# A change to a kernel

A Trainium2 kernel in raw Bass. Each change is traced through the code before it is run; then its result is given, and at the end why.

## The inputs

From the reference program:

~~~python
kernel_name = 'mk_macaron_d1_jaxref_r4_7d5bcb'
_drawn_inputs = setup_inputs
def setup_inputs(seed: int=0):
    np.random.seed(seed)
    _w = jnp.asarray
    def _L0_attn_setup():
        import jax, jax.numpy as jnp
        import numpy as np
        LOCAL_RADIUS = 127
        TOKENS_PER_BLOCK = 16
        NEG = -1000000000.0
        def _concat_3_blocks(x):
            p = jnp.pad(x, [(0, 0), (1, 1), (0, 0), (0, 0), (0, 0)])
            return jnp.concatenate([p[:, :-2], p[:, 1:-1], p[:, 2:]], axis=2)
        def _softmax_with_extra_logit(x, axis=-1):
            m = jnp.maximum(jax.lax.stop_gradient(x.max(axis, keepdims=True)), 0)
            unnorm = jnp.exp(x - m)
            denom = unnorm.sum(axis, keepdims=True) + jnp.exp(-m)
            return unnorm / denom
        key = jax.random.key(seed)
        ks = jax.random.split(key, 5)
        B, L, D, H, dh = (2, 1024, 256, 16, 64)
        return {'x': jax.random.normal(ks[0], (B, L, D), jnp.float32), 'Wq': jax.random.normal(ks[1], (D, H, dh), jnp.float32) * 0.02, 'Wk': jax.random.normal(ks[2], (D, H, dh), jnp.float32) * 0.02, 'Wv': jax.random.normal(ks[3], (D, H, dh), jnp.float32) * 0.02, 'Wo': jax.random.normal(ks[4], (H, dh, D), jnp.float32) * 0.02}
    _L0_attn_in = _L0_attn_setup()
    def _L0_ffn_setup():
        import jax, jax.numpy as jnp
        import numpy as np
        EPS = 1e-08
        def _ternary_linear(x, w):
            alpha = jnp.mean(jnp.abs(w))
            w_t = jnp.sign(w) * (jnp.abs(w) > 0.5 * alpha).astype(w.dtype)
            w_q = w + jax.lax.stop_gradient(w_t - w)
            d = x.shape[-1]
            rms = jnp.sqrt(jnp.sum(x * x, axis=-1, keepdims=True)) / jnp.sqrt(jnp.asarray(d, x.dtype))
            x_norm = x / (rms + EPS)
            return jnp.einsum('bsd,fd->bsf', x_norm, w_q)
        key = jax.random.key(seed)
        k1, k2, k3 = jax.random.split(key, 3)
        d_model, d_ff = (256, 1024)
        B, S = (4, 1024)
        x = jax.random.normal(k1, (B, S, d_model), dtype=jnp.float32)
        w_up = jax.random.normal(k2, (d_ff, d_model), dtype=jnp.float32) * 0.02
        w_down = jax.random.normal(k3, (d_model, d_ff), dtype=jnp.float32) * 0.02
        return {'x': x, 'w_up': w_up, 'w_down': w_down}
    _L0_ffn_in = _L0_ffn_setup()
    _d = {'L0_attn_x': _L0_attn_in['x'], 'L0_attn_Wq': _L0_attn_in['Wq'], 'L0_attn_Wk': _L0_attn_in['Wk'], 'L0_attn_Wv': _L0_attn_in['Wv'], 'L0_attn_Wo': _L0_attn_in['Wo'], 'L0_ffn_w_up': _L0_ffn_in['w_up'], 'L0_ffn_w_down': _L0_ffn_in['w_down']}
    _x0 = _d['L0_attn_x']
    _d['L0_attn_x'] = jax.random.normal(jax.random.fold_in(jax.random.key(seed), 1), (4, 2048, 256), dtype=_x0.dtype)
    del _x0
    return _d
def setup_inputs(seed=0):
    import zlib
    import numpy as np
    out = dict(_drawn_inputs(seed))
    spreads = {}
    factors = {'L0_attn_Wq': 2.959, 'L0_attn_Wk': 3.139}
    for name, (base, spread) in spreads.items():
        noise = np.random.default_rng([zlib.crc32(name.encode()), seed]).standard_normal(out[name].shape)
        drawn = base * np.exp(spread * noise) if base else spread * noise
        out[name] = jnp.asarray(drawn.astype(out[name].dtype))
    for name, factor in factors.items():
        out[name] = (out[name] * factor).astype(out[name].dtype)
    return out
~~~

## The kernel

This version passes the check below. Parts that the changes do not touch are left out, as marked.

~~~python
import concourse.bass as bass
import numpy as np
from concourse import mybir
from contextlib import ExitStack
F32 = mybir.dt.float32
F16 = mybir.dt.float16
BF16 = mybir.dt.bfloat16
I32 = mybir.dt.int32
U16 = mybir.dt.uint16
ALU = mybir.AluOpType
ACT = mybir.ActivationFunctionType
AX_X = mybir.AxisListType.X
# ... lines 13 to 15 left out
P = 128
# ... lines 17 to 20 left out
H, DH = 16, 64
HD = H * DH
NPAIR = H // 2
BATCH, SEQ = 4, 2048
NBLK = BATCH * SEQ // P
BLK_PER_BATCH = SEQ // P
TB = 4
TOK = TB * P
NTILE = NBLK // TB
GROUP = 16
GPB = P // GROUP
LN_EPS = 1e-5
RMS_EPS = 1e-8
NEG = -1.0e30
# ... lines 35 to 40 stand in the diff
        def sb(name, shape, dt):
            return ctx.enter_context(nc.sbuf_tensor(name, shape, dt))
        self.x = sb("x_resident", [P, FRONT + NBLK + BEHIND, D], F32)
        self.w_up = sb("w_up_ternary_T", [P, KD, FF], F16)
        self.w_down = sb("w_down_ternary_T", [P, NF, D], F16)
# ... lines 46 to 52 stand in the diff
        self.qk_scale = sb("qk_scale", [P, 1], F32)
        self.neg_qk_scale = sb("neg_qk_scale", [P, 1], F32)
        self.vo_scale = sb("vo_scale", [P, 1], F32)
    def block(self, n):
# ... lines 57 to 59 left out
def prepare(nc, w, x_in, wq, wk, wv, wo, w_up, w_down):
    with ExitStack() as ctx:
        def sb(name, shape, dt):
            return ctx.enter_context(nc.sbuf_tensor(name, shape, dt))
        def sem(name):
            return ctx.enter_context(nc.semaphore(name))
# ... lines 66 to 79 left out
        turned = [ctx.enter_context(nc.psum_tensor(f"turned{i}", [P, 4, P], F16)) for i in range(2)]
# ... lines 81 to 83 left out
        pool_step, consts_ready = sem("pool_step"), sem("consts_ready")
# ... lines 85 to 89 left out
        block = ctx.enter_context(nc.Block())
        @block.sync
        def _(sp):
            sp.dma_start(raw_up[:], w_up.rearrange("(c p) d -> p c d", p=P)).then_inc(up_loaded, 16)
            sp.dma_start(raw_down[:], w_down.rearrange("(c p) f -> p c f", p=P)).then_inc(down_loaded, 16)
            for r, a, loaded in zip(raw, (wq, wk, wv), raw_loaded):
                sp.dma_start(r[:].rearrange("p (k n) -> p k n", k=KD),
                             a.rearrange("(k p) h e -> p k (h e)", p=P)).then_inc(loaded, 16)
            sp.dma_start(raw[3][:].rearrange("p (c n) -> p c n", c=NPAIR),
                         wo.rearrange("h e d -> (h e) d").rearrange("(c p) d -> p c d", p=P)
                         ).then_inc(raw_loaded[3], 16)
            first = PRELOADED * TB
            sp.dma_start(w.x[:, FRONT:FRONT + first], x_in.rearrange("b (n p) d -> p (b n) d", p=P)[:, 0:first, :]
                         ).then_inc(x_loaded, 16)
            sp.wait_ge(x_loaded, 16)
        @block.gpsimd
        def _(pool):
            for t in (w.ident32, w.ident16, w.mask):
                nc.gpsimd.memset(t[:], 0.0).then_inc(pool_step, 1)
            nc.gpsimd.memset(w.group16[:], 1.0).then_inc(pool_step, 1)
            pool.wait_ge(pool_step, 4)
            for t in (w.ident32, w.ident16):
                nc.gpsimd.affine_select(out=t[:], in_=t[:], compare_op=ALU.not_equal, fill=1.0, base=0,
                                        pattern=[[-1, P]], channel_multiplier=1).then_inc(consts_ready, 1)
            nc.gpsimd.affine_select(out=w.group16[:], in_=w.group16[:], compare_op=ALU.is_ge, fill=0.0,
                                    base=0, pattern=[[-GROUP, GPB]], channel_multiplier=1).then_inc(pool_step, 1)
            pool.wait_ge(pool_step, 5)
# ... lines 117 to 125 stand in the diff
            pool.wait_ge(wmax_ready, 4)
            nc.gpsimd.partition_all_reduce(wmax_all[:], wmax[:], P, RMAX).then_inc(wmax_everywhere, 1)
        @block.vector
        def _(dve):
# ... lines 130 to 144 left out
            nc.vector.tensor_scalar(thr[:], absum_all[:], 1.0 / (FF * D), 0.5, ALU.mult, ALU.mult).then_inc(dve_step, 1)
# ... lines 146 to 148 left out
            for n, (src, dst) in enumerate(((raw_up, tern_up), (raw_down, tern_down))):
# ... lines 150 to 152 left out
                nc.vector.scalar_tensor_tensor(out=flat_out, in0=flat_in, scalar=thr[:, n:n + 1], in1=positive[:],
                                               op0=ALU.is_gt, op1=ALU.subtract).then_inc(tern_ready, 1)
# ... lines 155 to 162 left out
            nc.vector.tensor_scalar(inv2[:].bitcast(I32), pow2[:].bitcast(I32), -1, 0x7F000000,
                                    ALU.mult, ALU.add).then_inc(inv2_ready, 1)
# ... lines 165 to 169 left out
            for n, dst in enumerate([*w.wqkv, w.wo]):
                flat = dst[:].rearrange("p s a b -> p s (a b)")
                dve.wait_ge(high_ready, n + 1)
                nc.vector.scalar_tensor_tensor(out=flat[:, LO], in0=raw[n][:], scalar=inv2[:, n:n + 1],
# ... lines 174 to 180 stand in the diff
                    pe.wait_ge(turn_copied, n - 1)
                for j in range(4):
                    m = (4 * n + j) % 16
                    if n < 4:
                        k, f = divmod(m, NF)
                        src = tern_up[:, f, k * P:(k + 1) * P]
                    else:
                        f, k = divmod(m, KD)
                        src = tern_down[:, k, f * P:(f + 1) * P]
                    last = nc.tensor.transpose(turned[n % 2][:, j, :], src, w.ident16[:])
                last.then_inc(turn_done, 1)
        @block.scalar
        def _(act):
            up = w.w_up[:].rearrange("p k f -> p (k f)")
            down = w.w_down[:].rearrange("p f d -> p (f d)")
            for n in range(8):
                act.wait_ge(turn_done, n + 1)
                dst = (up if n < 4 else down)[:, (n % 4) * 512:(n % 4 + 1) * 512]
                nc.scalar.activation(dst, turned[n % 2][:].rearrange("p a b -> p (a b)"),
                                     ACT.Copy).then_inc(turn_copied, 1)
            act.wait_ge(inv2_ready, 1)
            for n, dst in enumerate([*w.wqkv, w.wo]):
                nc.scalar.activation(dst[:, HI].rearrange("p a b -> p (a b)"), raw[n][:], ACT.Copy,
                                     scale=inv2[:, n:n + 1]).then_inc(high_ready, 1)
def ffn_phase(nc, w, x_in=None, out=None):
    first = x_in is not None
    tag = "a" if first else "c"
    with ExitStack() as ctx:
        def sb(name, shape, dt):
            return ctx.enter_context(nc.sbuf_tensor(f"{name}_{tag}", shape, dt))
        def psum(name, shape, dt=F32):
            return ctx.enter_context(nc.psum_tensor(f"{name}_{tag}", shape, dt))
        def sem(name):
            return ctx.enter_context(nc.semaphore(f"{name}_{tag}"))
# ... lines 215 to 249 left out
        turned, xhi_ready, xlo_ready = sem("turned"), sem("xhi_ready"), sem("xlo_ready")
# ... lines 251 to 257 left out
        def separate(eng):
            eng.sem_inc(passed, 1)
        block = ctx.enter_context(nc.Block())
        def tiles(eng, step):
# ... lines 262 to 271 left out
        def _(sp):
# ... lines 273 to 295 left out
        def _(pool):
# ... lines 297 to 337 left out
        def _(dve):
# ... lines 339 to 460 left out
            before = count["n"]
# ... lines 462 to 470 left out
        def _(pe):
# ... lines 472 to 541 left out
        def _(act):
# ... lines 543 to 548 left out
            def hidden(t, b, pair):
                for f in (2 * pair, 2 * pair + 1):
                    act.wait_ge(up_done, t * NF + f + 1)
                    if not known(t) or t >= 1:
                        act.wait_ge(hlo_ready, t * 4 - 4 + pair + 1)
                    nc.scalar.activation(h[:, f], h_ps[f % 2][:], ACT.Gelu).then_inc(gelu_done, 1)
                both = slice(2 * pair, 2 * pair + 2)
                act.wait_ge(gelu_done, t * NF + 2 * pair + 2)
                if not known(t) or t >= 2:
                    act.wait_ge(down_done, (t - 1) * TB)
                nc.scalar.activation(hs[HI][b][:, both], h[:, both], ACT.Copy).then_inc(hhi_ready, 1)
                if not known(t) or t >= 1:
                    act.wait_ge(half_summed if pair < 2 else sqsum_ready, t)
                nc.scalar.activation(hsq[:, both], h[:, both], ACT.Square).then_inc(sq_done, 1)
            def step(t, b):
                if known(t) and t == 0:
                    x_hi(0, 0)
                for pair in range(4):
# ... lines 567 to 570 left out
                    if pair == 1 and first and (not known(t) or t >= 2):
                        act.wait_ge(xn2_ready, (t - 1) * TB)
                        act.wait_ge(g_done, t - 1)
                        nc.scalar.activation(xn2s[HI][:], xn2[:], ACT.Copy).then_inc(xn2hi_ready, 1)
            tiles(act, step)
def attention_phase(nc, w):
# ... lines 577 to 593 stand in the diff
    SIDE = RING
# ... lines 595 to 601 stand in the diff
    PRE_ITEMS = len(PRE)
    with ExitStack() as ctx:
        def sb(name, shape, dt):
            return ctx.enter_context(nc.sbuf_tensor(name, shape, dt))
        def psum(name, shape, dt=F32):
            return ctx.enter_context(nc.psum_tensor(name, shape, dt))
        def sem(name):
            return ctx.enter_context(nc.semaphore(name))
# ... lines 610 to 614 left out
        xn = sb("b_x_normed", [P, D], F32)
        xt = [sb(f"b_xT{n}", [P, KD, 2, P], F16) for n in range(2)]
# ... lines 617 to 624 stand in the diff
        extra = sb("extra_logit", [P, 2, H], F32)
        denom = sb("denominator", [P, H // 2], F32)
# ... lines 627 to 634 stand in the diff
            def __init__(self, name, ahead=0):
                self.sem, self.ahead = sem(name), ahead
# ... lines 637 to 651 stand in the diff
        hi_done = sem("hi_done")
        lo_done = sem("lo_done")
        var_done, rstd_done, xn_done = sem("b_var_done"), sem("b_rstd_done"), sem("b_xn_done")
        dve_step, cleared, half_set = sem("b_dve_step"), sem("b_cleared"), sem("half_set")
        y_cleared = sem("y_cleared")
        passed = sem("b_passed")
        block = ctx.enter_context(nc.Block())
        def separate(eng):
            eng.sem_inc(passed, 1)
        class At:
            def __init__(self, b, i):
# ... lines 663 to 668 stand in the diff
                self.items = self.round * (NI * RING) + (sides + PRE_ITEMS)
                self.his = self.round * ((NI - 1) * RING) + (sides + PRE_ITEMS)
                self.orders = [PLAIN] * RING
                if self.first:
# ... lines 673 to 679 left out
            def item(self, j, kind):
                return self.items + self.offset(j, kind)
# ... lines 682 to 684 left out
            def before(self, j):
                return self.items + sum(len(o) for o in self.orders[:j])
            def place(self, j, kind):
# ... lines 688 to 693 left out
                before = sum(n >= len(prefix) for n in banked) if j >= 0 else -1
                return bank_of_item(len([k for k in PRE_ORDER if k not in TURNS]) + before), at - banked[-2]
        class End(At):
# ... lines 697 to 702 stand in the diff
            return item_ps[n % 2]
        def pre_bank(index):
            return y_ps[0] if PRE_ORDER[index] == XTR else \
                bank_of_item(sum(k not in TURNS for k in PRE_ORDER[:index]))
# ... lines 707 to 720 left out
        def due_late(at, u):
            return finished(at, RING - 1, H - 1) if at.last and u == U - 1 else []
        def batches(eng, body):
            with eng.Fori(0, BATCH) as b:
                body(At(b, 0), b)
# ... lines 726 to 754 stand in the diff
            pool.wait_ge(half_set, 1)
# ... lines 756 to 797 stand in the diff
                for k in tiles:
                    for m, (a, b) in enumerate(((HI, HI), (HI, LO), (LO, HI))):
                        last = nc.tensor.matmul(out, left(k, a), right(k, b), start=(k == 0 and m == 0),
                                                stop=(k == n - 1 and m == 2))
                return last
            def bank_free(index, gap):
                pe.wait_ge(lo_done, index - (gap - 1))
            def project(kind, bank, source, pieces=(0, 1)):
                c = int(kind in SECOND)
                if kind not in VALUES:
                    wt = w.wqkv[1 if kind in KEYS else 0]
                    for r in range(4):
                        if r // 2 in pieces:
                            cols = slice((4 * c + r) * P, (4 * c + r + 1) * P)
                            last = parts(bank[:, r * P:(r + 1) * P], lambda k, s: wt[:, s, k, cols], source,
                                         range(KD), KD)
                else:
                    cols = slice(512 * c, 512 * c + 512)
# ... lines 816 to 823 left out
            def turn_y(h, e):
                bank = y_ps[h]
                y_done.wait(pe, e)
# ... lines 827 to 829 left out
            def project_out(bank, turned_y, pieces=(0, 1, 2, 3)):
                if 2 in pieces:
                    pe.wait_ge(lo_done, turned_y + 1)
                per = NPAIR // 4
                last = parts(bank[:, 0:D], lambda k, s: yt[:, s, k, :], lambda k, s: w.wo[:, s, k, :],
                             range(per * pieces[0], per * (pieces[-1] + 1)), NPAIR)
                if 3 in pieces:
# ... lines 837 to 853 stand in the diff
                        n += 1
# ... lines 855 to 888 stand in the diff
            def side_source(b):
                return lambda k, s: w.g[:, k, s, bass.ts(b, P)]
            def block_item(at, b, j, kind, pieces):
                index = at.item(j, kind)
                bank, gap = at.place(j, kind)
                if kind == XTR:
                    y_done.wait(pe, at.halves + 2 * j - 1)
# ... lines 896 to 900 left out
                if kind == YT1:
                    pe.wait_ge(lo_done, at.item(j, XTR) + 1)
# ... lines 903 to 912 left out
                else:
                    if kind == K0 and 0 in pieces:
                        pe.wait_ge(lo_done, at.item(j, XTR) + 1)
                    project(kind, bank, block_source(j if kind in (K0, K1, V0) else j + 1), pieces)
            for index, (kind, n) in enumerate(PRE):
# ... lines 918 to 921 left out
                if len(earlier) > 1:
                    bank_free(index, index - earlier[-2])
                pe.wait_ge(lo_done, PRE.index((XTR, n)) + 1)
                project(kind, pre_bank(index), side_source(0) if kind in (SK0, SV0) else block_source(n))
# ... lines 926 to 934 stand in the diff
                    for kind, piece in PIECES[h]:
                        if kind not in TURNS:
                            block_item(at, b, j, kind, (piece,))
                    if h == XTR_SLOT:
                        block_item(at, b, j, XTR, (0,))
                    if side in (SK0, SV0, SV1):
                        block_item(at, b, j, side, (0, 1))
                    values(at, u - PV_LAG)
# ... lines 943 to 958 stand in the diff
            pe.wait_ge(lo_done, end.items)
            project_out(item_ps[0], end.items)
        def destination(kind, part, xt_parity, slot):
# ... lines 962 to 980 left out
        def _(act):
            def high(kind, index, bank, xt_parity, slot, waits=()):
                act.wait_ge(item_done, index + 1)
                for s, n in waits:
# ... lines 985 to 997 stand in the diff
                    return
                waits = []
                if kind in (Q0, Q1, K0, K1, SK1):
                    waits = [(scores_done.sem, at.heads + H * j + scores_done.ahead)]
                if kind == SK0:
                    waits = [(scores_done.sem, at.heads + H * j + H // 2 + scores_done.ahead)]
                if kind == V0:
                    waits = [(pv_done.sem, at.heads + H * j + pv_done.ahead)]
                if kind == SV0:
                    waits = [(pv_done.sem, at.heads + (H * j + H // 2) + pv_done.ahead)]
                if kind == SV1:
                    waits = [(pv_done.sem, at.heads + pv_done.ahead)]
                high(kind, at.item(j, kind), at.place(j, kind)[0], j % 2, ring_slot(j, kind), waits)
# ... lines 1011 to 1017 stand in the diff
                    eight = slice(h - 7, h + 1)
                    nc.scalar.activation(extra[:, j % 2, eight], bias[:, j % 2, eight],
# ... lines 1020 to 1037 stand in the diff
            count = {"base": 0, "n": 0}
            def mark(ins):
                count["n"] += 1
                ins.then_inc(dve_step, 1)
            def step_done():
                dve.wait_ge(dve_step, count["base"] + count["n"])
            def low(kind, hi_index, bank, xt_parity, slot):
                dve.wait_ge(hi_done, hi_index + 1)
# ... lines 1046 to 1056 stand in the diff
                                               in1=w.block(n), op0=ALU.mult, op1=ALU.add).then_inc(lo_done, 1)
            def moments(n):
                mark(nc.vector.bn_stats(stats[:], w.block(n)))
# ... lines 1060 to 1063 left out
            def add_eps():
                step_done()
                nc.vector.tensor_scalar(var_eps[:], mv[:, 1:2], LN_EPS, None, ALU.add).then_inc(var_done, 1)
# ... lines 1067 to 1070 left out
            def normalise_x(n, items_before):
# ... lines 1072 to 1074 left out
                nc.vector.tensor_scalar(xn[:], w.block(n), mv[:, 0:1], rstd[:], ALU.subtract,
                                        ALU.mult).then_inc(xn_done, 1)
            def denominators(at, v):
                j, h = divmod(v, H)
                eight = slice(h - 7, h + 1)
                extra_done.wait(dve, at.halves + 2 * j + half(v))
# ... lines 1081 to 1084 left out
            def normalise_y(at, v, items_before):
                step_done()
                pv_done.wait(dve, at.heads + v)
                dve.wait_ge(item_done, items_before)
                nc.vector.tensor_tensor(y[half(v)][:].rearrange("p (h e) -> p h e", h=8),
                                        y_ps[half(v)][:].rearrange("p (h e) -> p h e", h=8),
                                        rden[:].unsqueeze(2).broadcast_to([P, 8, DH]),
                                        ALU.mult).then_inc(y_done.sem, 1)
# ... lines 1093 to 1100 left out
            def item(at, j, kind):
                if kind == OUTP:
                    add_out(at.item(j, kind), at.blocks + j - 1, at.place(j, kind)[0])
                else:
                    low(kind, at.hi(j, kind), at.place(j, kind)[0], j % 2, ring_slot(j, kind))
            before = count["n"]
            PER_ROUND = RING * (2 + 2 * 2)
            def body(at, b):
# ... lines 1109 to 1131 stand in the diff
                        moments(at.blocks + j + 3)
                    if h == STATS_SLOT + 1:
                        mean_variance()
                        add_eps()
                    if h == NORM_SLOT:
                        normalise_x(at.blocks + j + 3, at.item(j, XTR) + 1)
                    if h in (1, 9):
                        denominators(at, u - 2)
                    if h in (2, 10):
                        invert_denominators()
                    if h in (3, 11):
                        normalise_y(at, u - 4, at.before(j))
# ... lines 1144 to 1158 stand in the diff
            low(YT1, end.his, y_ps[1], 0, 0)
            add_out(end.items + 1, NBLK - 1, item_ps[0])
_INS = ["L0_attn_x", "L0_attn_Wq", "L0_attn_Wk", "L0_attn_Wv", "L0_attn_Wo", "L0_ffn_w_up", "L0_ffn_w_down"]
# ... lines 1162 to 1181 left out
~~~

## The check

Each version is built for the chip and then run in the instruction-level simulator with its race detector on. The run must end, and the outputs must be finite and agree with the reference within bounds. A version can fail by a data race, a semaphore race, a deadlock, NaN or inf, wrong values, a read of memory that it has not written, or a refusal by the build. The simulator fills memory that was never written with NaN and refuses most reads of bytes that still belong to an earlier tile.

## Change 1, to the kernel above

~~~diff
--- before.py
+++ after.py
@@ -35,6 +35,7 @@
 FRONT, BEHIND = 1, 3
 HI, LO = 0, 1
 INNER, FIRST, LAST = 0, 1, 2
+LEFT, SIDE_TILE, OWN, RIGHT = range(4)
 PRELOADED = 2
 class Persistent:
     def __init__(self, nc, ctx):
@@ -46,7 +47,7 @@
         self.wqkv = [sb(f"w{n}_split", [P, 2, KD, HD], F16) for n in "qkv"]
         self.wo = sb("wo_split", [P, 2, NPAIR, D], F16)
         self.g = sb("side_sums_T", [P, KD, 2, (BATCH + 1) * P], F16)
-        self.mask = sb("mask", [P, 3, 3 * P], BF16)
+        self.mask = sb("mask", [P, 4 * P], BF16)
         self.ident32 = sb("ident32", [P, P], F32)
         self.ident16 = sb("ident16", [P, P], F16)
         self.group16 = sb("group_one_hot", [P, GPB], F16)
@@ -117,9 +118,9 @@
             nc.gpsimd.affine_select(out=w.group16[:], in_=w.group16[:], compare_op=ALU.is_ge, fill=0.0,
                                     base=GROUP - 1, pattern=[[GROUP, GPB]],
                                     channel_multiplier=-1).then_inc(consts_ready, 1)
-            for place, compare, sign in ((INNER, ALU.not_equal, 1), (FIRST, ALU.is_gt, 1), (LAST, ALU.is_gt, -1)):
-                outer = w.mask[:, place, 0:P]
-                nc.gpsimd.affine_select(out=outer, in_=outer, compare_op=compare, fill=NEG, base=0,
+            for tile, sign in ((LEFT, -1), (RIGHT, 1)):
+                outer = w.mask[:, tile * P:(tile + 1) * P]
+                nc.gpsimd.affine_select(out=outer, in_=outer, compare_op=ALU.is_gt, fill=NEG, base=0,
                                         pattern=[[-sign, P]], channel_multiplier=sign).then_inc(consts_ready, 1)
             pool.wait_ge(absum_ready, 2)
             nc.gpsimd.partition_all_reduce(absum_all[:], absum[:], P, RADD).then_inc(absum_everywhere, 1)
@@ -174,7 +175,7 @@
                                                in1=flat[:, HI], op0=ALU.mult, op1=ALU.subtract)
         @block.tensor
         def _(pe):
-            pe.wait_ge(consts_ready, 6)
+            pe.wait_ge(consts_ready, 5)
             for n in range(8):
                 pe.wait_ge(tern_ready, 1 + n // 4)
                 if n >= 2:
@@ -577,17 +578,17 @@
     V1, Q0, XTR, Q1, K0, YT1, K1, OUTP, YT0, V0 = PLAIN = range(10)
     SK0, SK1, SV0, SV1 = range(10, 14)
     FIRST_ORDER = [SK1, V1, Q0, XTR, Q1, SV1, K0, YT1, K1, OUTP, YT0, V0]
-    LAST_ORDER = [V1, Q0, XTR, Q1, K0, YT1, K1, OUTP, SK0, YT0, V0, SV0]
+    LAST_ORDER = [V1, Q0, XTR, Q1, K0, YT1, K1, SK0, OUTP, YT0, V0, SV0]
     PIECES = [[(V1, 0)], [(V1, 1)], [(Q0, 0)], [(Q0, 1)], [(XTR, 0), (Q1, 0)], [(Q1, 1)], [(K0, 0)], [(K0, 1)],
               [(YT1, 0), (K1, 0)], [(K1, 1)], [(OUTP, 0)], [(OUTP, 1)], [(OUTP, 2)], [(OUTP, 3)],
               [(YT0, 0), (V0, 0)], [(V0, 1)]]
     XTR_SLOT = 4
     FIRST_SIDE = {0: SK1, 5: SV1}
-    LAST_SIDE = {13: SK0, 15: SV0}
-    AFTER_SK0 = len(LAST_ORDER) - LAST_ORDER.index(SK0) - 1
+    LAST_SIDE = {9: SK0, 15: SV0}
     TURNS = (XTR, YT1, YT0)
     KEYS, QUERIES, VALUES = (K0, K1, SK0, SK1), (Q0, Q1), (V0, V1, SV0, SV1)
     SECOND = (K1, Q1, V1, SK1, SV1, YT1)
+    CLEARED = 1 + 4 + 4 + 1 + 3
     N_PIECES = {k: 1 if k in TURNS else 4 if k == OUTP else 2 for k in range(14)}
     NI = len(PLAIN)
     RING = 4
@@ -595,7 +596,8 @@
     U = RING * H
     ROUNDS = BLK_PER_BATCH // RING
     STATS_SLOT, NORM_SLOT = 12, 14
-    EXP_LAG, TURN_LAG, PV_LAG = 1, 2, 3
+    SCORE_AHEAD, EXP_AHEAD, SPLIT_AHEAD, TURN_AHEAD, PV_LAG = 4, 3, 2, 1, 3
+    NBUF = 4
     PRE = [(XTR, 0), (K0, 0), (K1, 0), (XTR, 1), (V0, 0), (V1, 0), (K0, 1), (K1, 1), (V0, 1), (Q0, 0), (Q1, 0),
            (SV0, 0), (SK0, 0)]
     PRE_ORDER = [kind for kind, _ in PRE]
@@ -617,8 +619,9 @@
         qs = sb("q_parts", [P, 2, 2, HD], F16)
         kr = sb("k_parts", [P, RING + 1, 2, HD], F16)
         vr = sb("v_parts", [P, RING + 1, 2, HD], F16)
-        probs = [sb(f"probs{n}", [P, 3 * P], F32) for n in range(2)]
-        pt = [sb(f"probsT{n}", [P, 2, 5 * P], F16) for n in range(2)]
+        probs = [sb(f"probs{n}", [P, 4 * P], F32) for n in range(NBUF)]
+        parts_of = [sb(f"probs_split{n}", [P, 2, 4 * P], F16) for n in range(NBUF)]
+        pt = [sb(f"probsT{n}", [P, 2 * 4, P], F16) for n in range(NBUF)]
         score_max = sb("score_max", [P, 2, H], F32)
         bias = sb("exp_bias", [P, 2, H], F32)
         sums = sb("prob_sums", [P, 2, H], F32)
@@ -627,8 +630,7 @@
         rden = sb("inv_denominator", [P, H // 2], F32)
         y = [sb(f"y{n}", [P, HD // 2], F32) for n in range(2)]
         yt = sb("yT_parts", [P, 2, NPAIR, P], F16)
-        score_ps = [psum(f"score_ps{n}", [P, 4 * P]) for n in range(2)]
-        turn_ps = [psum(f"turn_ps{n}", [P, 4 * P]) for n in range(2)]
+        score_ps = [psum(f"score_ps{n}", [P, 4 * P]) for n in range(NBUF)]
         y_ps = [psum(f"y_ps{n}", [P, HD // 2]) for n in range(2)]
         item_ps = [psum(f"item_ps{n}", [P, 4 * P]) for n in range(2)]
         class Events:
@@ -637,15 +639,13 @@
             def wait(self, eng, n):
                 eng.wait_ge(self.sem, n + 1 + self.ahead)
         scores_done = Events("scores_done", 1)
-        max_done = Events("max_done", 2)
-        bias_done = Events("bias_done", 1)
-        exp_done = Events("exp_done", 2)
-        turned = Events("b_turned", TURN_LAG)
-        pthi_done = Events("pthi_done", TURN_LAG)
-        ptlo_done = Events("ptlo_done", TURN_LAG + 2)
-        merged = Events("merged")
-        parted = Events("parted", TURN_LAG + 1)
+        max_done = Events("max_done")
+        bias_done = Events("bias_done")
+        exp_done = Events("exp_done")
+        phi_done = Events("phi_done")
+        plo_done = Events("plo_done")
         pv_done = Events("pv_done", PV_LAG + 2)
+        turned = [sem(f"turned_back{n}") for n in range(NBUF)]
         extra_done = Events("extra_done", 1)
         y_done = Events("y_done", 2)
         item_done = sem("item_done")
@@ -663,6 +663,7 @@
                 self.first, self.last = (isinstance(i, int) and i == 0), (isinstance(i, int) and i == ROUNDS - 1)
                 self.round = b * ROUNDS + i
                 self.heads = self.round * U
+                self.fours = self.round * (U // NBUF)
                 self.halves = self.round * (2 * RING)
                 self.blocks = self.round * RING
                 sides = b * 4 + (0 if self.first else 2)
@@ -697,6 +698,7 @@
             def __init__(self):
                 self.first = self.last = False
                 self.heads, self.halves, self.blocks = NBLK * H, NBLK * 2, NBLK
+                self.fours = NBLK * H // NBUF
                 self.items = PRE_ITEMS + 4 * BATCH + NI * NBLK
                 self.his = PRE_ITEMS + 4 * BATCH + (NI - 1) * NBLK
         def bank_of_item(n):
@@ -726,29 +728,45 @@
                 with eng.Fori(1, ROUNDS - 1) as i:
                     body(At(b, i), b)
                 body(At(b, ROUNDS - 1), b)
-        OUTER, MIDDLE, OWN, LEFT, RIGHT = range(5)
-        BEYOND = 3
-        merged_cols = slice(0, 3 * P)
         def place_of(at, v):
             j = v // H
-            if at.first and j == 0:
+            if (at.first and j == 0) or (at.last and j == RING):
                 return FIRST
             if (at.last and j == RING - 1) or (at.first and j < 0) or isinstance(at, End):
                 return LAST
             return INNER
-        def score_tiles(at, v):
+        def columns(place):
+            return slice(P if place == FIRST else 0, 3 * P if place == LAST else 4 * P)
+        def tiles_of(at, v):
             j, place = v // H, place_of(at, v)
-            left, right = (j - 1) % RING, (j + 1) % RING
-            tiles = [(OUTER, right if place == FIRST else left), (MIDDLE, SIDE), (OWN, j % RING)]
-            return tiles + ([(BEYOND, right)] if place == INNER else [])
-        def value_tiles(at, v):
-            j, place = v // H, place_of(at, v)
-            left, right = (j - 1) % RING, (j + 1) % RING
-            inner = [(MIDDLE, SIDE), (OWN, j % RING)]
-            return inner + ([(LEFT, left), (RIGHT, right)] if place == INNER
-                            else [(OUTER, right if place == FIRST else left)])
+            tiles = [(LEFT, (j - 1) % RING), (SIDE_TILE, SIDE), (OWN, j % RING), (RIGHT, (j + 1) % RING)]
+            return [(t, slot) for t, slot in tiles if (t, place) not in ((LEFT, FIRST), (RIGHT, LAST))]
+        def turn_count(at, v):
+            return (at.fours + v // NBUF + 2) * 16
         def half(v):
             return (v % H) // (H // 2)
+        @block.sync
+        def _(sp):
+            def turn_probs(at, v):
+                plo_done.wait(sp, at.heads + v)
+                separate(sp)
+                pv_done.wait(sp, at.heads + v - NBUF)
+                separate(sp)
+                sp.dma_start_transpose(pt[v % NBUF][:], parts_of[v % NBUF][:].rearrange("p s n -> p (s n)")
+                                       ).then_inc(turned[v % NBUF], 16)
+            def body(at, b):
+                for u in range(U):
+                    turn_probs(at, u + TURN_AHEAD)
+            sp.wait_ge(cleared, CLEARED)
+            for n in range(NBUF):
+                sp.dma_start_transpose(pt[n][:], parts_of[n][:].rearrange("p s n -> p (s n)")).then_inc(turned[n], 16)
+                sp.wait_ge(turned[n], 16)
+            for v in range(TURN_AHEAD):
+                turn_probs(At(0, 0), v)
+            batches(sp, body)
+            end = End()
+            for n in range(NBUF):
+                sp.wait_ge(turned[n], turn_count(end, n if n < TURN_AHEAD else n - NBUF))
         @block.gpsimd
         def _(pool):
             nc.gpsimd.memset(minus_half[:], -0.5).then_inc(half_set, 1)
@@ -756,42 +774,38 @@
             def inverse_deviation(n):
                 pool.wait_ge(var_done, n + 1)
                 nc.gpsimd.tensor_tensor(rstd[:], var_eps[:], minus_half[:], ALU.pow).then_inc(rstd_done, 1)
+            def negate_max(at, v):
+                j, h = divmod(v, H)
+                max_done.wait(pool, at.heads + v)
+                nc.gpsimd.tensor_tensor(bias[:, j % 2, h:h + 1], score_max[:, j % 2, h:h + 1],
+                                        w.neg_qk_scale[:], ALU.mult).then_inc(bias_done.sem, 1)
+            def split_low(at, v):
+                cols = columns(place_of(at, v))
+                phi_done.wait(pool, at.heads + v)
+                nc.gpsimd.tensor_tensor(parts_of[v % NBUF][:, LO, cols], probs[v % NBUF][:, cols],
+                                        parts_of[v % NBUF][:, HI, cols], ALU.subtract).then_inc(plo_done.sem, 1)
             def body(at, b):
                 for u in range(U):
                     j, h = divmod(u, H)
-                    max_done.wait(pool, at.heads + u)
-                    nc.gpsimd.tensor_tensor(bias[:, j % 2, h:h + 1], score_max[:, j % 2, h:h + 1],
-                                            w.neg_qk_scale[:], ALU.mult).then_inc(bias_done.sem, 1)
-                    part_outer(at, u - TURN_LAG)
+                    split_low(at, u + SPLIT_AHEAD)
+                    negate_max(at, u + SCORE_AHEAD)
                     if h == STATS_SLOT + 1:
                         inverse_deviation(at.blocks + j + 3)
-            def part_outer(at, v):
-                ptlo_done.wait(pool, at.heads + v)
-                pv_done.wait(pool, at.heads + v - 2)
-                if place_of(at, v) != INNER:
-                    parted.wait(pool, at.heads + v - 1)
-                    pool.sem_inc(parted.sem, 1)
-                    return
-                separate(pool)
-                for t, sign in ((LEFT, 1), (RIGHT, -1)):
-                    last = nc.gpsimd.affine_select(out=pt[v % 2][:, :, t * P:(t + 1) * P], in_=pt[v % 2][:, :, 0:P],
-                                                   compare_op=ALU.is_gt, fill=0.0, base=0,
-                                                   pattern=[[0, 2], [-sign, P]], channel_multiplier=sign)
-                last.then_inc(parted.sem, 1)
-            pool.sem_inc(parted.sem, 1)
-            pool.sem_inc(bias_done.sem, 1)
             inverse_deviation(0)
             nc.gpsimd.memset(vr[:, 2:], 0.0).then_inc(cleared, 1)
             inverse_deviation(1)
-            for t in (*probs, *pt, yt):
+            for t in (*probs, *parts_of, yt):
                 nc.gpsimd.memset(t[:], 0.0).then_inc(cleared, 1)
             nc.gpsimd.memset(sums[:], 1.0).then_inc(cleared, 1)
             nc.gpsimd.memset(bias[:], 0.0).then_inc(cleared, 1)
             nc.gpsimd.memset(extra[:], 1.0).then_inc(cleared, 1)
             inverse_deviation(2)
+            start = At(0, 0)
+            for v in range(SCORE_AHEAD):
+                negate_max(start, v)
+                if v < SPLIT_AHEAD:
+                    split_low(start, v)
             batches(pool, body)
-            part_outer(End(), -2)
-            part_outer(End(), -1)
         @block.tensor
         def _(pe):
             def parts(out, left, right, tiles, n):
@@ -837,17 +851,17 @@
                     last.then_inc(item_done, 1)
             def block_source(n):
                 return lambda k, s: xt[n % 2][:, k, s, :]
-            def scores(at, u):
-                j, h = divmod(u, H)
-                pair = h // 2
-                max_done.wait(pe, at.heads + u - 1)
-                opens = place_of(at, u) == FIRST
-                if h == 0:
-                    pe.wait_ge(lo_done, at.before(j) - AFTER_SK0 if opens else at.item(j - 1, K0) + 1)
+            def scores(at, v):
+                j, h = divmod(v, H)
+                pair, place = h // 2, place_of(at, v)
+                if v >= NBUF:
+                    max_done.wait(pe, at.heads + v + 1 - NBUF)
+                if h == 0 and v:
+                    pe.wait_ge(lo_done, at.item(j - 1, SK0 if place == FIRST else K0) + 1)
                 if h == H // 2:
-                    pe.wait_ge(lo_done, at.item(j, SK1) + 1 if opens else at.item(j - 1, K1) + 1)
+                    pe.wait_ge(lo_done, at.item(j, SK1) + 1 if place == FIRST else at.item(j - 1, K1) + 1)
                 cols = slice(pair * P, (pair + 1) * P)
-                todo, started = score_tiles(at, u), False
+                todo, started = tiles_of(at, v), False
                 while todo:
                     (t, slot), n = todo[0], 1
                     while n < len(todo) and todo[n][1] == slot + n:
@@ -855,34 +869,26 @@
                     todo = todo[n:]
                     for q_part, k_part in ((HI, HI), (HI, LO), (LO, HI)):
                         ends = not todo and q_part == LO
-                        even = nc.tensor.matmul(score_ps[0][:, t * P:(t + n) * P], qs[0:DH, j % 2, q_part, cols],
-                                                kr[0:DH, slot:slot + n, k_part, cols],
+                        even = nc.tensor.matmul(score_ps[v % NBUF][:, t * P:(t + n) * P],
+                                                qs[0:DH, j % 2, q_part, cols], kr[0:DH, slot:slot + n, k_part, cols],
                                                 start=not started, stop=ends, skip_group_check=True)
-                        odd = nc.tensor.matmul(score_ps[1][:, t * P:(t + n) * P], qs[DH:P, j % 2, q_part, cols],
-                                               kr[DH:P, slot:slot + n, k_part, cols],
+                        odd = nc.tensor.matmul(score_ps[v % NBUF + 1][:, t * P:(t + n) * P],
+                                               qs[DH:P, j % 2, q_part, cols], kr[DH:P, slot:slot + n, k_part, cols],
                                                start=not started, stop=ends, skip_group_check=True)
                         started = True
                 even.then_inc(scores_done.sem, 1)
                 odd.then_inc(scores_done.sem, 1)
-            def turn_probs(at, v):
-                exp_done.wait(pe, at.heads + v)
-                for t in (OUTER, MIDDLE, OWN):
-                    last = nc.tensor.transpose(turn_ps[v % 2][:, t * P:(t + 1) * P],
-                                               probs[v % 2][:, t * P:(t + 1) * P], w.ident32[:])
-                last.then_inc(turned.sem, 1)
             def values(at, v):
                 j, h = divmod(v, H)
                 if h == 0:
                     pe.wait_ge(lo_done, at.item(j, V1) + 1)
                 if h == H // 2:
                     pe.wait_ge(lo_done, at.item(j, YT1) + 1)
-                ptlo_done.wait(pe, at.heads + v)
+                pe.wait_ge(turned[v % NBUF], turn_count(at, v))
                 out = y_ps[half(v)][:, (h % 8) * DH:(h % 8 + 1) * DH]
-                passes = [(t, slot, a, b) for t, slot in value_tiles(at, v) for a, b in ((HI, HI), (HI, LO), (LO, HI))]
+                passes = [(t, slot, a, b) for t, slot in tiles_of(at, v) for a, b in ((HI, HI), (HI, LO), (LO, HI))]
                 for n, (t, slot, a, b) in enumerate(passes):
-                    if n == 6:
-                        parted.wait(pe, at.heads + v)
-                    last = nc.tensor.matmul(out, pt[v % 2][:, a, t * P:(t + 1) * P],
+                    last = nc.tensor.matmul(out, pt[v % NBUF][:, 4 * a + t, :],
                                             vr[:, slot, b, h * DH:(h + 1) * DH],
                                             start=(n == 0), stop=(n == len(passes) - 1))
                 last.then_inc(pv_done.sem, 1)
@@ -926,9 +932,8 @@
             def body(at, b):
                 for u in range(U):
                     j, h = divmod(u, H)
-                    turn_probs(at, u - TURN_LAG)
                     if u % 2 == 0:
-                        scores(at, u)
+                        scores(at, u + SCORE_AHEAD)
                     side = side_item(at, j, h)
                     if side == SK1:
                         block_item(at, b, j, side, (0, 1))
@@ -943,16 +948,16 @@
                     for kind, piece in PIECES[h]:
                         if kind in (YT0, YT1):
                             block_item(at, b, j, kind, (piece,))
-            pe.wait_ge(cleared, 9)
+            pe.wait_ge(cleared, CLEARED)
             pe.wait_ge(y_cleared, 1)
             pe.wait_ge(lo_done, PRE_ITEMS)
             pe.sem_inc(pv_done.sem, 2)
             pe.sem_inc(scores_done.sem, 1)
+            for v in range(0, SCORE_AHEAD, 2):
+                scores(At(0, 0), v)
             batches(pe, body)
             end = End()
-            turn_probs(end, -2)
             values(end, -3)
-            turn_probs(end, -1)
             values(end, -2)
             values(end, -1)
             turn_y(1, end.halves - 1)
@@ -985,13 +990,8 @@
                     act.wait_ge(s, n)
                 dst, src = destination(kind, HI, xt_parity, slot), result(kind, bank)
                 nc.scalar.activation(dst, src, ACT.Copy).then_inc(hi_done, 1)
-            def turned_high(at, v):
-                turned.wait(act, at.heads + v)
-                pv_done.wait(act, at.heads + v - 2)
-                nc.scalar.activation(pt[v % 2][:, HI, merged_cols], turn_ps[v % 2][:, merged_cols],
-                                     ACT.Copy).then_inc(pthi_done.sem, 1)
             for index, (kind, n) in enumerate(PRE):
-                waits = [(cleared, 9)] if kind == SV0 else []
+                waits = [(cleared, CLEARED)] if kind == SV0 else []
                 high(kind, index, pre_bank(index), n % 2, SIDE if kind in (SV0, SK0) else n, waits)
             def item(at, j, kind):
                 if kind == OUTP:
@@ -1011,7 +1011,7 @@
             def exponentials(at, v):
                 j, h = divmod(v, H)
                 bias_done.wait(act, at.heads + v)
-                head = probs[v % 2][:]
+                head = probs[v % NBUF][:, columns(place_of(at, v))]
                 nc.scalar.activation(head, head, ACT.Exp, bias=bias[:, j % 2, h:h + 1],
                                      scale=w.qk_scale[:], accum_out=sums[:, j % 2, h:h + 1]).then_inc(exp_done.sem, 1)
                 if h % 8 == 7:
@@ -1020,18 +1020,16 @@
                                          ACT.Exp).then_inc(extra_done.sem, 1)
             def body(at, b):
                 for u in range(U):
-                    turned_high(at, u - TURN_LAG)
-                    exponentials(at, u - EXP_LAG)
+                    exponentials(at, u + EXP_AHEAD)
                     for n, kind in due(at, u):
                         item(at, n, kind)
                     for n, kind in due_late(at, u):
                         item(at, n, kind)
-            act.sem_inc(exp_done.sem, 1)
+            act.sem_inc(extra_done.sem, 1)
+            for v in range(EXP_AHEAD):
+                exponentials(At(0, 0), v)
             batches(act, body)
             end = End()
-            turned_high(end, -2)
-            exponentials(end, -1)
-            turned_high(end, -1)
             high(YT1, end.items, y_ps[1], 0, 0)
         @block.vector
         def _(dve):
@@ -1046,11 +1044,25 @@
                 dst, hi = (destination(kind, part, xt_parity, slot) for part in (LO, HI))
                 src = result(kind, bank)
                 nc.vector.tensor_tensor(dst, src, hi, ALU.subtract).then_inc(lo_done, 1)
-            def turned_low(at, v):
-                pthi_done.wait(dve, at.heads + v)
-                cols = merged_cols
-                nc.vector.tensor_tensor(pt[v % 2][:, LO, cols], turn_ps[v % 2][:, cols], pt[v % 2][:, HI, cols],
-                                        ALU.subtract).then_inc(ptlo_done.sem, 1)
+            def largest(at, v):
+                j, h = divmod(v, H)
+                cols = columns(place_of(at, v))
+                scores_done.wait(dve, at.heads + v)
+                if v >= NBUF:
+                    separate(dve)
+                    plo_done.wait(dve, at.heads + v - NBUF)
+                    separate(dve)
+                nc.vector.tensor_tensor_reduce(out=probs[v % NBUF][:, cols], in0=score_ps[v % NBUF][:, cols],
+                                               in1=w.mask[:, cols], scale=1.0, scalar=0.0, op0=ALU.add, op1=ALU.max,
+                                               accum_out=score_max[:, j % 2, h:h + 1]).then_inc(max_done.sem, 1)
+            def split_high(at, v):
+                cols = columns(place_of(at, v))
+                exp_done.wait(dve, at.heads + v)
+                separate(dve)
+                dve.wait_ge(turned[v % NBUF], turn_count(at, v - NBUF))
+                separate(dve)
+                nc.vector.tensor_copy(parts_of[v % NBUF][:, HI, cols],
+                                      probs[v % NBUF][:, cols]).then_inc(phi_done.sem, 1)
             def add_out(index, n, bank):
                 dve.wait_ge(item_done, index + 1)
                 nc.vector.scalar_tensor_tensor(out=w.block(n), in0=bank[:, 0:D], scalar=w.vo_scale[:],
@@ -1109,23 +1121,8 @@
                 count["base"], count["n"] = at.round * PER_ROUND + before, 0
                 for u in range(U):
                     j, h = divmod(u, H)
-                    turned.wait(dve, at.heads + u - 2)
-                    scores_done.wait(dve, at.heads + u)
-                    place = place_of(at, u)
-                    if place == INNER:
-                        separate(dve)
-                        nc.vector.copy_predicated(score_ps[u % 2][:, 0:P], w.mask[:, LAST, 0:P].bitcast(U16),
-                                                  score_ps[u % 2][:, BEYOND * P:(BEYOND + 1) * P]
-                                                  ).then_inc(merged.sem, 1)
-                    else:
-                        dve.sem_inc(merged.sem, 1)
-                    turned_low(at, u - TURN_LAG)
-                    merged.wait(dve, at.heads + u)
-                    separate(dve)
-                    nc.vector.tensor_tensor_reduce(out=probs[u % 2][:], in0=score_ps[u % 2][:, merged_cols],
-                                                   in1=w.mask[:, place, :],
-                                                   scale=1.0, scalar=0.0, op0=ALU.add, op1=ALU.max,
-                                                   accum_out=score_max[:, j % 2, h:h + 1]).then_inc(max_done.sem, 1)
+                    split_high(at, u + SPLIT_AHEAD)
+                    largest(at, u + SCORE_AHEAD)
                     for n, kind in due(at, u):
                         item(at, n, kind)
                     if h == STATS_SLOT:
@@ -1144,15 +1141,15 @@
                     for n, kind in due_late(at, u):
                         item(at, n, kind)
                 assert count["n"] == PER_ROUND
-            dve.wait_ge(cleared, 9)
-            dve.sem_inc(max_done.sem, max_done.ahead)
-            dve.sem_inc(ptlo_done.sem, 2)
+            dve.wait_ge(cleared, CLEARED)
             dve.sem_inc(y_done.sem, 1)
+            for v in range(SCORE_AHEAD):
+                largest(At(0, 0), v)
+                if 1 <= v <= SPLIT_AHEAD:
+                    split_high(At(0, 0), v - 1)
             batches(dve, body)
             end = End()
             count["base"], count["n"] = before + PER_ROUND * BATCH * ROUNDS, 0
-            turned_low(end, -2)
-            turned_low(end, -1)
             denominators(end, -1)
             invert_denominators()
             normalise_y(end, -1, end.items)
~~~

### Trace

1. The hunks in order.
- Tile constants LEFT..RIGHT are added. `w.mask` becomes [P, 4P] BF16. Two `affine_select`s replace three, and `consts_ready` is awaited at 5.
- `LAST_ORDER` moves SK0 ahead of OUTP, `LAST_SIDE` moves it from slot 13 to 9, and `CLEARED` is added.
- Lookaheads of 4/3/2/1 and `NBUF = 4` are added.
- `probs`, `pt` and `score_ps` go to four buffers, `parts_of` is new, and `turn_ps` goes.
- Semaphores: `phi_done`, `plo_done` and `turned[4]` come in; `merged`, `parted` and the pt ones go.
- `fours`, `columns`, `tiles_of` and `turn_count` are added.
- An SP program issues DMA transposes. Pool splits the low part and negates the max. PE drops its transposes of `probs`. ACT drops `turned_high` and keeps its exponentials and items. DVE runs `largest` and `split_high`.

2. Mask. Two identities, one group and two tiles give `consts_ready` 5, matching the new wait. LEFT has sign -1: pattern +1, channel -1, kept where col - p > 0. The distance is 128 + p - col, at most 127 exactly when col > p. RIGHT keeps p > col, likewise correct. The zero memset is ordered by `pool_step` 4.

3. Space. PSUM: 4 score + 2 y + 2 item = 8 banks, each [P,512] fp32, which is exact. SBUF grows by 8192 (`parts_of`), 3072 (`pt`) and 5120 (`probs`), less 1280 (mask): about 15 KB. Large printed tensors: x 69632, ternary weights 8192, qkv 24576, wo 8192, g 5120, phase b about 85000; the sum is near 202.5 KB against roughly 213 KB. The unprinted phase tensors look small beside that margin.

4. `CLEARED`: vr 1, probs 4, parts_of 4, yt 1, then sums, bias, extra: 13 = 1+4+4+1+3. `pt` has no memset; are its first reads unwritten? SP waits 13, then transposes each zeroed `parts_of[n]` into `pt[n]` and waits 16. `values(-3)` waits `turned[1]` for (0 - 1 + 2)*16 = 16, so it reads zeros.

5. Score banks. `scores(4)` writes banks 0 and 1, held by heads 0 and 1, and waits `max_done` for 4+1-4+1 = 2. Both readers are finished. In general the wait is heads+v-2, exactly the previous pair. DVE waits `scores_done` >= v+2 with one pre-increment, so head v's bank is complete; the odd matmul writes a different bank. Row tiles 0:64 and 64:128 keep separate banks, as the Trainium skill on PSUM requires. Only the first matmul per bank has `start`, and the columns DVE reads through `columns(place)` are those that `tiles_of` writes.

6. Buffer reuse around v and v+4.
- `largest(v+4)` overwrites probs after `plo_done` v, which follows exp v and split_high v.
- `split_high(v+4)` overwrites the high part after `turned` reaches turn_count(v), so the DMA has finished reading.
- `split_low(v+4)` waits `phi_done`, inheriting that order.
- The DMA of v waits `plo_done` v+1 and `pv_done` v-4+1+5 = v+2. For v=0 that is the initial 2; for v=1 it is 3, after `values(-3)`, the reader of pt[1].
Full multiples of 16 on one semaphore per slot are the form the Trainium skill's DMA page asks for. All transposes come from the SP queue, so the two-stream corruption does not arise.

7. Start-up order. DVE: largest 0, largest 1, split 0, largest 2, split 1, largest 3. Pool: negate 0, low 0, negate 1, low 1, negate 2, negate 3. ACT: exp 0, 1, 2. Split 0 needs exp 0, which needs negate 0; negate 1 follows low 0; split 1 needs exp 1. In body u=0 split 2 needs exp 2, available, and largest 4 needs PE's scores 4, whose wait is already met. Low 2 and negate 4 follow. No cycle.

8. Removed waits in `values`. Did `ptlo_done` protect y_ps from the normalising read? For h=0 the `lo_done` of V1(j) lies after YT0 of j-1 in item order, which follows the y reading. For h=8 the wait is on YT1(j), after half 1 was normalised. Both halves stay ordered by printed waits.

9. Earlier scores and key/query overwrites. Block j+1's first scores are issued at slot 12 of j; K0 ends at slot 7, and Q0, Q1 precede K0. Q and K writers wait `scores_done` heads+16j+1, meaning every head before block j, the last readers of their slots. At batch end SK0 now runs at slot 9 after K1, waits for eight heads of the block, and `scores(64)` waits `item(3, SK0)`. OUTP begins at slot 10, agreeing with the new order. SK1 at slot 0 is needed at slot 4. The bodies of `offset`, `hi`, `due` and `place` are left out; the printed order and slots agree with each other.

10. `extra_done`: one ACT increment replaces the dummy exponentials(-1). `denominators(-1)` needs -2+1+1+1 = 1, and reads sums and extra that Pool set to 1, behind DVE's `cleared` wait. Reuse of sums two blocks later goes through `largest`, later in DVE's FIFO queue.

11. The tail. In the last round heads 1024 to 1027 are phantoms. Their keys and queries come from blocks 64 and 65, inside BEHIND = 3, and are projected anyway. They reach scores, max, two splits and one transpose, with no output. SP's last waits: slot 0, (256+0+2) = 258 increments = 1 + 256 + 1; slot 1, 257 = 1 + 256. All reachable.

12. The transpose's legality. Source [128, 1024] fp16, destination [128, 8, 128] in SBUF, issued from SP, 2-byte, partitions a multiple of 16, buffers 2048 B: within the Trainium skill's table. Block 4a+t holds part a, tile t, matching `pt[...][:, 4*a+t, :]`. Unwritten edge columns hold zeros or old finite data, and `tiles_of` skips them. The skill does not say whether the builder takes this 3-D form, so some doubt remains.

13. Weighing. No printed count or order fails. The riskiest new access is the DMA from `parts_of` into `pt`; it is closed by `pv_done.wait(sp, at.heads + v - NBUF)` and by DVE's wait on `turned[v % NBUF]`. The forecast is a pass, with residual doubt on the blocked transpose form and the left-out item helpers.

Verdict before the run: it passes the check (chance of passing: 75 in 100).

### Result

The version passed the check.

## Why change 1 passed

A near version deadlocked:

~~~text
DeadlockException: Deadlock detected!
simulate(): machine quiescent with 9 timeline(s) still parked — deadlock:
  Core 0: PL waits for DVE, DVE waits for ACT, ACT waits for PL.
  The program has branches, so an instruction said to be still to come may never run.
  Core 0: PL is stuck at I-4064 (TensorTensor, kernel.py:785): phi_done (Sem154) is 4 and must be >= 5. DVE I-14057 (TensorCopy, kernel.py:1063) adds 1 on each pass of its loop, and DVE is stuck in that loop at I-14098; 191 more instructions would add to it.
[cut]
~~~

From that version to this one:

~~~diff
--- before.py
+++ after.py
@@ -1026,4 +1026,5 @@
                     for n, kind in due_late(at, u):
                         item(at, n, kind)
+            act.sem_inc(extra_done.sem, 1)
             for v in range(EXP_AHEAD):
                 exponentials(At(0, 0), v)
~~~

The easiest place to break is the first `denominators` call. At u = 1 DVE runs `denominators(at, u - 2)` with v = -1, so `extra_done.wait` asks for -2 + 1 + 1 + 1 = 1. In the old kernel ACT's `exponentials(at, u - EXP_LAG)` at u = 0 was head -1, whose h % 8 is 7, so it raised `extra_done`. With `EXP_AHEAD` ACT starts at head 0, and its first own increment comes from head 7, at u = 4. `act.sem_inc(extra_done.sem, 1)` supplies the missing count.

The near version lacks only that line. DVE has issued `split_high` for heads 0 to 3 and then most likely parks in `denominators(-1)`. `phi_done` therefore stays at 4, and Pool's `split_low` of head 4 needs 5, exactly as the message prints. Pool's `negate_max` of head 6 stands behind that wait, so ACT lacks the bias for head 6 and never reaches head 7. The message names the same ring: Pool on DVE, DVE on ACT, ACT on Pool. The part shown does not name the semaphores of the last two waits; the code gives them as `extra_done` and, likely, `bias_done`.

The rule comes from the code: a wait for a head before the first needs a count that something still supplies.

On a chip. No chip run of this version is shown, and a pass in the simulator leaves that open.

The trace in hindsight. The forecast was right. Step 10 decided it: it set `act.sem_inc(extra_done.sem, 1)` against the dummy head -1 and recounted the wait as 1. Step 7's "No cycle" followed the queues only through u = 0; the near version's ring closes at u = 1 to 3, and step 10 is what covers it. Step 13 ranked the transpose buffers as riskiest and did not mention this count.

Recounted: `cleared` 13, `turned` 258 and 257, about 15 KB growth, 8 banks.

The pass settles step 12's doubt about the 3-D transpose form for the build and simulator, and step 3's space estimate. Step 9 rested partly on left-out helpers, as it said.

To carry over. When a pipeline's lag is turned into a lead, list every semaphore that the dropped negative-index trips raised, conditional ones included. Check that each remaining wait for a negative index still has a source of its count that does not depend on anything the waiter does only after that wait.
